# A change to a kernel

A Trainium2 kernel in raw Bass. Each change is traced through the code before it is run; then its result is given, and at the end why.

## The inputs

From the reference program:

~~~python
kernel_name = 'mk_xattn_ffn_d1_seqx_r4_61b588'
~~~

The reference program's inputs, by name, type and shape:

~~~text
x: float32 [4, 1024, 256]
ctx_1024: float32 [4, 77, 256]
fside_Bx16_0: float32 [4, 16]
L0_xattn_ln1_w: float32 [256]
L0_xattn_ln1_b: float32 [256]
L0_xattn_ln2_w: float32 [256]
L0_xattn_ln2_b: float32 [256]
L0_xattn_Wq: float32 [256, 1024]
L0_xattn_Wkv: float32 [256, 2048]
L0_xattn_Wout: float32 [1024, 256]
L0_ffn_Wr: float32 [256, 9]
L0_ffn_Wg: float32 [9, 256, 704]
L0_ffn_Wu: float32 [9, 256, 704]
L0_ffn_Wd: float32 [9, 704, 256]
~~~

## The kernel

This version passes the check below. Parts that the changes do not touch are left out, as marked.

~~~python
import math
from contextlib import ExitStack
import concourse.bass as bass
from concourse import mybir
F32 = mybir.dt.float32
F32R = mybir.dt.float32r
F16 = mybir.dt.float16
I32 = mybir.dt.int32
U32 = mybir.dt.uint32
ALU = mybir.AluOpType
ACT = mybir.ActivationFunctionType
AX_X = mybir.AxisListType.X
P = 128
B, S, D = 4, 1024, 256
M, H, DH = 77, 16, 64
INNER = H * DH
E, FI = 9, 704
KT = D // P
T = B * S // P
TB = S // P
HK = H * M
EX = E + 1
HKE = HK + EX
DE = D + EX
KC = (HK + P - 1) // P
KLAST = HK - (KC - 1) * P
PAIRS = H // 2
BM = B * M
CR = (BM + P - 1) // P
EPS = 1e-5
QK_SCALE = float(DH) ** -0.5
BATCH_ROWS = [[(max(r * P, b * M) - r * P, min(r * P + P, b * M + M) - r * P, b)
               for b in range(B) if max(r * P, b * M) < min(r * P + P, b * M + M)] for r in range(CR)]
BATCH_PARTS = [[(i0, i1, b) for r0, r1, b in rows for i0, i1 in ((r0, r1 - (r1 - r0) % 16), (r1 - (r1 - r0) % 16, r1)) if i0 < i1]
               for rows in BATCH_ROWS]
KV_PIECES = [slice(n * INNER + i * INNER // 2, n * INNER + (i + 1) * INNER // 2) for i in range(2) for n in range(2)]
# ... lines 37 to 48 stand in the diff
PT_GROUPS = [(c, min(c + 4, KC)) for c in range(0, KC, 4)]
NG = len(PT_GROUPS)
W = 256
WB = W // P
REGION = B * S + W
MAX_TILES = B * S // W
EARLY = 3
EARLY_ROWS = EARLY * W
EARLY_SEEN = 27
NP = 2 * B * S // W - EARLY
NS = 8
SINGLES_AFTER = (2, 5, 9, 12, 16, 19, 23, 26)
SEGS = 2 * E
assert EARLY_SEEN * 2 * P >= E * EARLY_ROWS
SPARE = 5 * W
ROWS = E * REGION + SPARE
GATE, TOKEN = D, D + 1
ROW = D + 2
FC = (FI + P - 1) // P
FHALF = FI - (FC - 1) * P
FULL = (FC - 1) * P
UNITS = FC // 2
GU = 2 * FI
GUCOLS = KT * GU
WCOLS = GUCOLS + FC * D
PIECES = [(n * FI, (n + 1) * FI) for n in range(2 * KT)] + [(GUCOLS, WCOLS - D), (WCOLS - D, WCOLS)]
assert FHALF * 2 == P and len(PIECES) == 2 * UNITS
UNIT_COLS = [[(2 * u * P, min(2 * u + 2, FC) * P), (FI + FHALF + 2 * u * P, min(FI + FHALF + (2 * u + 2) * P, GU))] for u in range(UNITS)]
WEIGHT_SLOTS = 3
NOTES = 3
TILES = [(WB, n - EARLY) for n in range(EARLY)]
for pair in range(NP):
    TILES.append((WB, pair))
# ... lines 82 to 96 left out
def program(nc, x, ctx_rows, fside, ln1_w, ln1_b, ln2_w, ln2_b, wq, wkv, wout, wr, wg, wu, wd, wout_turned, out):
    valmat_dram = nc.dram_tensor("valmat_dram", (B, H, M, DE), F32).ap()
    expert_in = nc.dram_tensor("expert_in", (ROWS, ROW), F32).ap()
    with ExitStack() as ctx:
        def sem(name):
            return ctx.enter_context(nc.semaphore(name))
        def sb(name, shape, dt=F32, on=ctx):
            return on.enter_context(nc.sbuf_tensor(name, shape, dt))
# ... lines 105 to 111 left out
        res1 = sb("res1", [P, WB, D], F32, late)
        late.close()
        xs = sb("xs", [P, T * D])
        wout_from = T * D - PAIRS * DE
        wout_sb = xs[:, wout_from:].rearrange("p (c n) -> p c n", c=PAIRS)
        v_from = wout_from - PAIRS * BM
        v_whole = xs[:, v_from:v_from + PAIRS * P * (CR - 1)].rearrange("p (r c n) -> p r c n", r=CR - 1, c=PAIRS)
        v_last = xs[:, v_from + PAIRS * P * (CR - 1):wout_from].rearrange("p (c n) -> p c n", c=PAIRS)
# ... lines 120 to 122 left out
        before = sb("before", [P, P], F16)
# ... lines 124 to 137 left out
        wr_sb = sb("wr_sb", [P, KT, EX])
# ... lines 139 to 149 left out
        top_slot = [sb(f"top_slot{i}", [P, 2], I32) for i in range(4)]
        rows_on = ExitStack()
        x_dev = sb("x_dev", [P, T], F32, rows_on)
        x_lack = sb("x_lack", [P, T, E], F32, rows_on)
        before_f = x_lack[:].rearrange("p t e -> p (t e)")[:, 0:P]
        x_logits = [sb(f"x_logits{i}", [P, E], F32, rows_on) for i in range(4)]
        centre = sb("centre", [P, E], F32, rows_on)
        y_stats = sb("y_stats", [P, 6], F32, rows_on)
        y_mv = sb("y_mv", [P, 2], F32, rows_on)
        y_var = sb("y_var", [P, 1], F32, rows_on)
        y_rstd = sb("y_rstd", [P, 1], F32, rows_on)
        row_min = [sb(f"row_min{i}", [P, H], F32, rows_on) for i in range(2)]
        row_sum = [sb(f"row_sum{i}", [P, H], F32, rows_on) for i in range(2)]
        row_inv = [sb(f"row_inv{i}", [P, H], F32, rows_on) for i in range(2)]
        logits = sb("logits", [P, E], F32, rows_on)
        top8 = sb("top8", [P, 8], F32, rows_on)
        top8_id = sb("top8_id", [P, 8], U32, rows_on)
        pick = sb("pick", [P, 2, E], F32, rows_on)
        picks = sb("picks", [P, E], F16, rows_on)
        picked = sb("picked", [P, 2, E], F32, rows_on)
        slot_f = sb("slot_f", [P, 2], F32, rows_on)
        seen = sb("seen", [P, E], F32, rows_on)
        top_seen = sb("top_seen", [P, 8], F32, rows_on)
        att = ExitStack()
        zn = [sb(f"zn{i}", [P, D], F32, att) for i in range(2)]
        zn_t = [[sb(f"zn_t{i}_{n}", [P, KT, P], F32R, att) for n in ("hi", "lo")] for i in range(2)]
        x_stats = sb("x_stats", [P, T, 6], F32, att)
        x_mean = sb("x_mean", [P, T], F32, att)
        x_var = sb("x_var", [P, T], F32, att)
        x_odd = sb("x_odd", [P, T], F32, att)
        x_off = sb("x_off", [P, T], F32, att)
        x_rstd = sb("x_rstd", [P, T], F32, att)
# ... lines 182 to 191 stand in the diff
        prep.close()
        keymat = [sb(f"keymat_{n}", [P, B, KT * HKE], F32R, att) for n in ("hi", "lo")]
        prep = ExitStack()
        wq_head = sb("wq_head", [P, PAIRS, 2, D], F32, prep)
        k_head = sb("k_head", [P, PAIRS, 2, BM], F32, prep)
        early = ExitStack()
        wkv_sb = sb("wkv_sb", [P, KT, 2 * INNER], F32, early)
        c_stats = sb("c_stats", [P, CR, 6], F32, early)
        c_mv = sb("c_mv", [P, CR, 2], F32, early)
        c_rstd = sb("c_rstd", [P, CR], F32, early)
        ln_rows = sb("ln_rows", [2 * KT, P], F32, early)
        side_row = sb("side_row", [1, B * H], F32, early)
        c_parts = [sb(f"c_{n}", [P, KT, BM], F32R, early) for n in ("hi", "lo")]
        ln_cols = sb("ln_cols", [P, 2, KT], F32, early)
        side = sb("side", [P, B, H], F32, early)
        side_scale = sb("side_scale", [P, B, H], F32, early)
# ... lines 208 to 213 stand in the diff
        whole = ExitStack()
        late_f = sb("late_f", [P, 2, KC, DE], F32, whole)
        whole.close()
        valmat_hi = sb("valmat_hi", [P, 2, KC, DE], F32R, att)
        whole = ExitStack()
        valmat_f = sb("valmat_f", [P, 2, KC, DE], F32, whole)
        whole.close()
        valmat_lo = sb("valmat_lo", [P, 2, KC, DE], F32R, att)
        late_st = [x[:, 1, i:i + STORE_HEADS, :] for x in (late_f, valmat_f) for i in (0, STORE_HEADS)]
        att.close()
        ffn = ExitStack()
        tok = [sb(f"tok{i}", [P, WB, ROW], F32, ffn) for i in range(2)]
        tok_t = [[sb(f"tok_t{i}_{n}", [P, KT, W], F32R, ffn) for n in ("hi", "lo")] for i in range(2)]
        sb("line_gap0", [P, 16], F32, ffn)
        wgt_hi = [sb("wgt_hi0", [P, WCOLS], F32R, ffn)]
        wgt_lo = [sb("wgt_lo0", [P, WCOLS], F32R, ffn)]
        gate_act = [sb(f"gate_act{i}", [P, 2, W], F32, ffn) for i in range(2)]
        hid_f = [sb(f"hid_f{i}", [P, 2, W], F32, ffn) for i in range(2)]
        sb("line_gap1", [P, 16], F32, ffn)
        hid = [[sb("hid0_hi", [P, FC, W], F32R, ffn), sb("hid0_lo", [P, FC, W], F32R, ffn)],
               [sb("hid1_hi", [P, FC, W], F32R, ffn), hid1_lo]]
        res = [sb("res0", [P, WB, D], F32, ffn), res1]
        tok_gate = sb("tok_gate", [P, NOTES, WB], F32, ffn)
        tok_id = sb("tok_id", [P, NOTES, WB], I32, ffn)
        wgt = sb("wgt", [P, WEIGHT_SLOTS, WCOLS], F32, ffn)
        wgt_hi.append(sb("wgt_hi1", [P, WCOLS], F32R, ffn))
        tables = ExitStack()
        count = sb("count", [P, E], F32, tables)
        tiles_of = sb("tiles_of", [P, E], F32, tables)
        tiles_upto = sb("tiles_upto", [P, E], F32, tables)
        jump = sb("jump", [P, E], F32, tables)
        past = sb("past", [P, NP, E], F32, tables)
# ... lines 246 to 293 left out
        wkv_loaded = [sem(f"wkv_loaded{i}") for i in range(len(KV_PIECES))]
        wkv_hi_made = sem("wkv_hi_made")
        wkv_split = sem("wkv_split")
        ctx_made = sem("ctx_made")
        wr_loaded = sem("wr_loaded")
        small_turned = sem("small_turned")
        small_made = sem("small_made")
        act_turned = sem("act_turned")
        dve_turned = sem("dve_turned")
        ctx_hi = sem("ctx_hi")
        ctx_split = sem("ctx_split")
        wq_loaded = sem("wq_loaded")
        wout_loaded = sem("wout_loaded")
        wout_turned_loaded = sem("wout_turned_loaded")
        wr_cols_hi = sem("wr_cols_hi")
        wr_cols_split = sem("wr_cols_split")
        small_loaded = sem("small_loaded")
        consts_zero = sem("consts_zero")
        consts_made = sem("consts_made")
        ctx_stats = sem("ctx_stats")
        ctx_rstd = sem("ctx_rstd")
        ctx_normed = sem("ctx_normed")
        ln2_loaded = sem("ln2_loaded")
        ln2_gap_made = sem("ln2_gap_made")
        wq_gap_made = sem("wq_gap_made")
        wq_scaled = sem("wq_scaled")
        wq_const_made = sem("wq_const_made")
        router_made = sem("router_made")
        x_counted = sem("x_counted")
        x_chain = sem("x_chain")
        x_lack_begun = sem("x_lack_begun")
        x_lack_made = sem("x_lack_made")
        halves_filled = sem("halves_filled")
# ... lines 327 to 332 stand in the diff
        val_moved = [sem(f"val_moved{i}") for i in range(2)]
        mat_made = sem("mat_made")
        mat_hi = sem("mat_hi")
        mat_lo = sem("mat_lo")
        val_stored = [sem(f"val_stored{i}") for i in range(STORE_BUFFERS)]
        valmat_loaded = sem("valmat_loaded")
        valmat_hi_made = sem("valmat_hi_made")
        valmat_split = sem("valmat_split")
        x_off_made = sem("x_off_made")
        zn_ready = sem("zn_ready")
        turn_done = sem("turn_done")
        turn_moved = sem("turn_moved")
        zn_split = sem("zn_split")
        scores_done = sem("scores_done")
        row_min_made = sem("row_min_made")
        exp_done = sem("exp_done")
        sum_done = sem("sum_done")
        inv_done = sem("inv_done")
        prob_ready = sem("prob_ready")
        prob_turned = sem("prob_turned")
        prob_moved = sem("prob_moved")
        prob_split = sem("prob_split")
        att_done = sem("att_done")
        att_added = sem("att_added")
        y_stats_made = sem("y_stats_made")
        y_var_made = sem("y_var_made")
        y_rstd_made = sem("y_rstd_made")
        xn_ready = sem("xn_ready")
        picks_ready = sem("picks_ready")
        ranks_done = sem("ranks_done")
        slot_ready = sem("slot_ready")
        scattered = [sem(f"scattered{i}") for i in range(4)]
        scatters_begun = sem("scatters_begun")
# ... lines 366 to 410 left out
        PREP = PREP_V + PAIRS + 1
# ... lines 412 to 450 left out
            return min(P, BM - r * P)
        def key_place(m):
            return m // KT, m % KT
        VAL_CHUNKS = [(0, 3), (3, 6), (6, KC - 1), (KC - 1, KC)]
        def val_chunk(vals, b, g):
            c0, c1 = VAL_CHUNKS[g]
            return vals[0:P if c1 < KC else KLAST, b % 2, c0:c1, :]
        def has(s, lag):
            return 0 <= s - lag < T
        def turned_chunks(c0, c1):
            return [(P, c0, c1)]
        def turned_bank(t, g, rows, m0, m1):
            return banks[0:rows, 3 + (t * NG + g) % 2, m0 * P:m1 * P].rearrange("p (c n) -> p c n", n=P)
        def val_banks(m):
            first = 2 * (m % 2) if m < SOON_VALS else 3 + 3 * (m % 2)
            return banks[:, first:first + 2, 0:DE]
        def late_vals(s):
            return range(SOON_VALS + s * LATE_VALS, min(SOON_VALS + (s + 1) * LATE_VALS, VALS))
        def result_bank(t, a):
            if t == NT - 1 and a:
                return bank[7 - t % 2][:, 0:D]
            return bank[6 + t % 2][:, a * D:(a + 1) * D]
        block = ctx.enter_context(nc.Block())
        @block.sync
        def _(sp):
            rows = ctx_rows.rearrange("b k d -> (b k) d")
            whole = (CR - 1) * P
            sp.dma_start(c_sb[:, 0:CR - 1, :], rows[0:whole].rearrange("(r p) d -> p r d", p=P)).then_inc(ctx_loaded, 16)
            sp.dma_start(c_sb[0:BM - whole, CR - 1, :], rows[whole:]).then_inc(ctx_loaded, 16)
            for i, v in enumerate((ln1_w, ln1_b)):
                sp.dma_start(ln_rows[i * KT:(i + 1) * KT, :], v.rearrange("(k p) -> k p", p=P)).then_inc(small_loaded, 16)
            sp.dma_start(side_row[:], fside.rearrange("b h -> (b h)").unsqueeze(0)).then_inc(small_loaded, 16)
# ... lines 483 to 492 stand in the diff
            def load_x(i):
                t0, t1 = X_PARTS[i]
                sp.dma_start(xs[:, t0 * D:t1 * D].rearrange("p (t d) -> p t d", d=D),
                             tokens[:, t0:t1, :]).then_inc(x_loaded[i], 16)
            load_x(0)
            load_x(1)
            def store_vals(n):
                group, r = store_place(n)
                heads = slice(group * STORE_HEADS, (group + 1) * STORE_HEADS)
                for moved in val_moved:
                    sp.wait_ge(moved, n + 1)
                for r0, r1, b in BATCH_PARTS[r]:
                    k = r * P + r0 - b * M
                    sp.dma_start(valmat_dram[b, heads, k:k + r1 - r0, :].rearrange("h k n -> k h n"),
                                 staging(n)[r0:r1]).then_inc(val_stored[n % STORE_BUFFERS], 16)
            for n in range(SOON_STORES):
                store_vals(n)
            for n in range(SOON_STORES, SOON_STORES + STORE_BUFFERS):
                sp.wait_ge(val_stored[n % STORE_BUFFERS], stored_before(n))
            def store_sums(t0, t1, stored=sums_stored):
                sp.wait_ge(att_added, t1)
                sp.dma_start(out[t0 * P:t1 * P, :].rearrange("(t p) d -> p t d", p=P),
                             xs[:, t0 * D:t1 * D].rearrange("p (t d) -> p t d", d=D)).then_inc(stored, 16)
            def load_valmat(b):
                rows = valmat_dram[b].rearrange("h k n -> (h k) n")
                sp.dma_start(valmat_f[:, b % 2, 0:KC - 1, :],
                             rows[0:(KC - 1) * P].rearrange("(c p) n -> p c n", p=P)).then_inc(valmat_loaded, 16)
                sp.dma_start(valmat_f[0:KLAST, b % 2, KC - 1, :], rows[(KC - 1) * P:]).then_inc(valmat_loaded, 16)
            load_valmat(0)
            for n in range(SOON_STORES, STORES):
                store_vals(n)
            for n in range(STORES, STORES + STORE_BUFFERS):
# ... lines 525 to 534 left out
            sp.dma_start(out[B * S:, :].rearrange("(a p) d -> p a d", p=P), blank[:, :, 0:D]).then_inc(sums_stored, 16)
# ... lines 536 to 654 left out
        def _(pool):
# ... lines 656 to 660 left out
            nc.gpsimd.memset(wr_sb[:, :, E:], 0.0).then_inc(consts_zero, 1)
            nc.gpsimd.memset(euler[:], math.e).then_inc(consts_zero, 1)
            pool.wait_ge(consts_zero, 7)
            nc.gpsimd.affine_select(out=ident[:], in_=ident[:], compare_op=ALU.not_equal, fill=1.0, base=0,
                                    pattern=[[-1, P]], channel_multiplier=1).then_inc(consts_made, 1)
            nc.gpsimd.affine_select(out=before_f, in_=ones[:], compare_op=ALU.is_gt, fill=0.0, base=0,
                                    pattern=[[1, P]], channel_multiplier=-1).then_inc(consts_made, 1)
            for to, step, n in ((expert_ids, 1, E), (region_start, REGION, E), (picks_sum, REGION // P, E), (tile_ids, 1, NP)):
                nc.gpsimd.iota(to[:], pattern=[[step, n]], base=0, channel_multiplier=0,
                               allow_small_or_imprecise_dtypes=True).then_inc(consts_made, 1)
            nc.gpsimd.iota(pair_start[:, 0:E - 1], pattern=[[REGION, E - 1]], base=0, channel_multiplier=0,
                           allow_small_or_imprecise_dtypes=True)
            nc.gpsimd.iota(pair_start[:, E - 1:E], pattern=[[REGION, 1]], base=(E - 1) * REGION - P, channel_multiplier=0,
                           allow_small_or_imprecise_dtypes=True)
            for to, first in ((tile_steps, 0), (half_steps, P)):
                nc.gpsimd.iota(to[:], pattern=[[W, MAX_TILES]], base=first, channel_multiplier=0,
                               allow_small_or_imprecise_dtypes=True).then_inc(consts_made, 1)
            for to, first, n in ((token_ids[:], 0, T), (blank[:, :, TOKEN], B * S, WB)):
                nc.gpsimd.iota(to, pattern=[[P, n]], base=first, channel_multiplier=1,
                               allow_small_or_imprecise_dtypes=True).then_inc(blank_made, 1)
            pool.wait_ge(consts_made, 2)
            nc.gpsimd.tensor_copy(before[:], before_f).then_inc(consts_made, 1)
            nc.gpsimd.tensor_copy(ones_h[:], ones[:]).then_inc(consts_made, 1)
            pool.wait_ge(ctx_stats, 1)
            nc.gpsimd.tensor_tensor(c_rstd[:], c_rstd[:], minus_half[:, 0:CR], ALU.pow).then_inc(ctx_rstd, 1)
            pool.wait_ge(ln2_loaded, 32)
            nc.gpsimd.tensor_tensor(ln2_rows[:, 1, :], ln2_rows[:, 1, :], ln2_rows[:, 0, :], ALU.subtract).then_inc(ln2_gap_made, 1)
            pool.wait_ge(wq_loaded, 16)
            pool.wait_ge(ln2_gap_made, 1)
            for c0, c1 in WQ_PARTS:
                nc.gpsimd.tensor_tensor(wq_gap[:, c0:c1, :], wq_sb[:, c0:c1, :],
                                        ln2_rows[:, 1, :].unsqueeze(1).to_broadcast([P, c1 - c0, D]), ALU.mult).then_inc(wq_gap_made, 1)
            pool.wait_ge(wq_gap_made, len(WQ_PARTS))
# ... lines 694 to 699 stand in the diff
                own = slice(b * TB, (b + 1) * TB)
                done = b * X_CHAIN
                mean, odd, var = (z[:, own] for z in (x_mean, x_odd, x_var))
                pool.wait_ge(x_counted, b + 1)
                nc.gpsimd.tensor_tensor(odd, x_stats[:, own, 4], x_stats[:, own, 1], ALU.subtract).then_inc(x_chain, 1)
                nc.gpsimd.tensor_tensor(var, x_stats[:, own, 2], x_stats[:, own, 5], ALU.add).then_inc(x_chain, 1)
                nc.gpsimd.tensor_tensor(mean, x_stats[:, own, 1], x_stats[:, own, 4], ALU.add).then_inc(x_chain, 1)
                pool.wait_ge(x_chain, done + 2)
                nc.gpsimd.tensor_tensor(odd, odd, odd, ALU.mult).then_inc(x_chain, 1)
                nc.gpsimd.tensor_scalar(var, var, 4.0 / D, None, ALU.mult).then_inc(x_chain, 1)
                pool.wait_ge(x_chain, done + 5)
                nc.gpsimd.tensor_tensor(var, var, odd, ALU.add).then_inc(x_chain, 1)
            def x_root(b, part):
                cols = slice(b * TB + part * TB // 2, b * TB + (part + 1) * TB // 2)
                done = b * X_CHAIN + 6 + 2 * part
                pool.wait_ge(x_chain, done)
                nc.gpsimd.tensor_scalar(x_var[:, cols], x_var[:, cols], (1.0 + EPS) / 4, EPS * EPS, ALU.mult, ALU.add).then_inc(x_chain, 1)
                pool.wait_ge(x_chain, done + 1)
                nc.gpsimd.tensor_tensor(x_rstd[:, cols], x_var[:, cols], minus_half[:, 0:TB // 2], ALU.pow).then_inc(x_chain, 1)
            def x_offset(b):
                own = slice(b * TB, (b + 1) * TB)
                done = b * X_CHAIN + 10
                mean, off, dev, var, rstd = (z[:, own] for z in (x_mean, x_off, x_dev, x_var, x_rstd))
                pool.wait_ge(x_chain, done)
                nc.gpsimd.tensor_tensor(off, mean, rstd, ALU.mult).then_inc(x_chain, 1)
                nc.gpsimd.tensor_tensor(dev, var, rstd, ALU.mult).then_inc(x_chain, 1)
                pool.wait_ge(x_chain, done + 2)
                nc.gpsimd.tensor_scalar(off, off, -0.5, 1.0, ALU.mult, ALU.add).then_inc(x_off_made, 1)
                nc.gpsimd.tensor_scalar(mean, mean, 0.5, None, ALU.mult).then_inc(x_chain, 1)
            def x_lacks(b):
                own = slice(b * TB, (b + 1) * TB)
                pool.wait_ge(x_chain, b * X_CHAIN + X_CHAIN)
# ... lines 732 to 747 left out
            def second_row(t, c):
                row = xn[c % 4]
                nc.gpsimd.tensor_copy(row[:, 1, 0:D], row[:, 0, 0:D]).then_inc(rows_made, 1)
# ... lines 751 to 763 left out
            def gate_sum(t, c):
                pool.wait_ge(gap_exp_done, t + 1)
                nc.gpsimd.tensor_tensor(gate_den[c % 2][:], gap_exp[c % 2][:], ones[:, 0:1], ALU.add).then_inc(gate_den_made, 1)
# ... lines 767 to 773 left out
            def y_root(t):
                pool.wait_ge(y_stats_made, t + 1)
                nc.gpsimd.tensor_tensor(y_var[:], y_mv[:, 1:2], eps[:], ALU.add).then_inc(y_var_made, 1)
# ... lines 777 to 831 left out
            def add_results(t):
                i = t % 2
                for a in range(TILES[t][0]):
                    pool.wait_ge(res_ready, BLOCKS_TO[t] + a + 1)
                    nc.gpsimd.indirect_dma_start(out, bass.IndirectOffsetOnAxis(ap=tok_id[:, t % NOTES, a:a + 1], axis=0),
                                                 res[i][:, a, :], None, compute_op=ALU.add).then_inc(added, 16)
# ... lines 838 to 846 left out
        def _(act):
# ... lines 848 to 852 left out
            nc.scalar.activation(wq_head[:].rearrange("p c i n -> p (c i) n"),
                                 ones[:, 0:1].unsqueeze(1).to_broadcast([P, H, D]), ACT.Copy, scale=1.0 / D).then_inc(halves_filled, 1)
            round_kv(range(1))
            act.wait_ge(small_made, 1)
            act.wait_ge(ctx_made, 1)
            nc.scalar.activation(c_t[:, 0, :], prep_bank(0)[:, 0:BM], ACT.Identity,
                                 bias=ln_cols[:, 1, 0:1], scale=ln_cols[:, 0, 0:1]).then_inc(act_turned, 1)
            act.wait_ge(act_turned, 1)
            nc.scalar.activation(c_parts[0][:, 0, :], c_t[:, 0, :], ACT.Copy).then_inc(ctx_hi, 1)
            act.wait_ge(dve_turned, 1)
            nc.scalar.activation(c_parts[0][:, 1, :], c_t[:, 1, :], ACT.Copy).then_inc(ctx_hi, 1)
            round_kv(range(1, len(KV_PIECES)))
            def move_values(c):
                act.wait_ge(prep_made, PREP_V + c + 1)
                src = prep_bank(PREP_V + c)
                nc.scalar.activation(v_whole[:, :, c, :], src[:, 0:(CR - 1) * P].rearrange("p (r n) -> p r n", n=P), ACT.Copy)
                nc.scalar.activation(v_last[:, c, :], src[:, (CR - 1) * P:BM], ACT.Copy).then_inc(prep_moved, 1)
            def query_consts(g):
                act.wait_ge(wq_gap_made, g + 1)
                for c in range(*WQ_PARTS[g]):
                    ins = nc.scalar.activation(wq_gap[:, c, :], wq_gap[:, c, :], ACT.Copy, scale=1.0 / D, accum_out=wq_const[:, c:c + 1])
                ins.then_inc(wq_const_made, 1)
            def query_head(c):
                g = next(i for i, (c0, c1) in enumerate(WQ_PARTS) if c < c1)
                act.wait_ge(wq_scaled, g + 1)
                act.wait_ge(wq_const_made, g + 1)
                for i in range(2):
                    rows = slice(i * DH, (i + 1) * DH)
                    ins = nc.scalar.activation(wq_head[rows, c, i, :], wq_sb[rows, c, :], ACT.Identity, bias=wq_const[rows, c:c + 1])
                ins.then_inc(heads_made, 1)
            for c in range(PAIRS):
                move_values(c)
# ... lines 885 to 899 stand in the diff
                                               wr_sb[:, k, :].unsqueeze(1).to_broadcast([P, B, EX]), ACT.Copy)
                ins.then_inc(wr_cols_hi, 1)
            def val_move(m):
                n, c = val_place(m)
                rows = context_rows(store_place(n)[1])
                act.wait_ge(val_made, m + 1)
                if n >= STORE_BUFFERS:
                    act.wait_ge(val_stored[n % STORE_BUFFERS], stored_before(n))
                nc.scalar.activation(staging(n)[0:rows, 2 * c:2 * c + 2, :], val_banks(m)[0:rows], ACT.Copy).then_inc(val_moved[m % 2], 1)
            def normed_plus_one(t, i):
                act.wait_ge(x_off_made, t // TB + 1)
                nc.scalar.activation(zn[i][:], xs[:, t * D:(t + 1) * D], ACT.Identity,
                                     bias=x_off[:, t:t + 1], scale=x_rstd[:, t:t + 1]).then_inc(zn_ready, 1)
            def turn_move(s, c):
                act.wait_ge(turn_done, s + 2)
                nc.scalar.activation(zn_t[(c + 1) % 2][0][:], bank[5][:, 0:KT * P].rearrange("p (k n) -> p k n", n=P),
                                     ACT.Copy).then_inc(turn_moved, 1)
            for m in range(MATS):
                h, k = key_place(m)
                at = k * HKE + h * M
                if m == TURN_AT:
                    turn_move(-1, -1)
                act.wait_ge(mat_made, m + 1)
                nc.scalar.activation(keymat[0][:, :, at:at + M], mat_bank(m)[:, 0:BM].rearrange("p (b k) -> p b k", b=B),
                                     ACT.Copy).then_inc(mat_hi, 1)
                if m % 2 and m < SOON_VALS:
                    val_move(m - 1)
                    if m % 4 == 1:
                        val_move(m)
                if m == SOON_VALS:
                    round_router()
                if m == X_OFF_AT:
                    normed_plus_one(0, 0)
            def softmax_exp(t, c, i):
                act.wait_ge(row_min_made, t * len(SCORE_BANKS) + i + 1)
                h0, h1 = SCORE_BANKS[i]
                for h in range(h0, h1):
                    ins = nc.scalar.activation(prob[c % 2][:, h * M:(h + 1) * M], bank[i][:, (h - h0) * M:(h - h0 + 1) * M],
                                               ACT.Exp, bias=row_min[c % 2][:, h:h + 1], scale=-1.0,
                                               accum_out=row_sum[c % 2][:, h:h + 1])
                ins.then_inc(exp_done, 1)
# ... lines 941 to 943 left out
            def prob_round(t, c, g):
                act.wait_ge(prob_turned, t * NG + (g + 1))
                c0, c1 = PT_GROUPS[g]
                for rows, m0, m1 in turned_chunks(c0, c1):
                    ins = nc.scalar.activation(prob_t[c % 2][0][0:rows, m0:m1, :],
                                               turned_bank(c, g, rows, m0 - c0, m1 - c0), ACT.Copy)
                ins.then_inc(prob_moved, 1)
# ... lines 951 to 1003 left out
            def early_round(u):
# ... lines 1005 to 1007 left out
                for c0, c1 in UNIT_COLS[u]:
                    ins = nc.scalar.activation(hi[:, :, c0:c1], src[:, :, c0:c1], ACT.Copy)
                ins.then_inc(early_hi, 1)
# ... lines 1011 to 1113 left out
        def _(pe):
# ... lines 1115 to 1125 left out
            idle(IDLE[0])
# ... lines 1127 to 1133 left out
            idle(IDLE[1])
# ... lines 1135 to 1140 left out
            def turned_keys(c):
                pe.wait_ge(wkv_split, 1 if c < PAIRS // 2 else 3)
# ... lines 1143 to 1145 left out
            def turned_values(c):
                pe.wait_ge(wkv_split, 2 if c < PAIRS // 2 else 4)
                turned_kv(fill(PREP_V + c), PAIRS + c).then_inc(prep_made, 1)
# ... lines 1149 to 1152 left out
            for c in range(4, PAIRS):
                turned_keys(c)
                turned_values(c)
            pe.wait_ge(wr_loaded, 16)
            pe.wait_ge(wout_turned_loaded, 16)
            to = fill(PREP - 1)
            for c in range(PAIRS):
                for k in range(KT):
                    nc.tensor.matmul(to[:, c * EX:(c + 1) * EX], wout_t[:, k, c * P:(c + 1) * P], wr_sb[:, k, :],
                                     start=k == 0, stop=k == KT - 1)
            for k in range(KT):
                mm = nc.tensor.matmul(to[:, PAIRS * EX:(PAIRS + 1) * EX], ones[:], wr_sb[:, k, :], start=k == 0, stop=k == KT - 1)
            mm.then_inc(router_made, 1)
            pe.wait_ge(wout_loaded, 16)
            def val(m):
                n, c = val_place(m)
                group, r = store_place(n)
                rows = context_rows(r)
                c += group * STORE_PAIRS
                if m < 2:
                    pe.wait_ge(prep_moved, PREP)
                else:
                    pe.wait_ge(val_moved[m % 2], (m - 2) // 2 + 1)
                for i in range(2):
                    half = slice(i * DH, (i + 1) * DH)
                    mm = nc.tensor.matmul(val_banks(m)[0:rows, i, :], v_t[r][half, c, :], wout_sb[half, c, :],
                                          start=True, stop=True)
                mm.then_inc(val_made, 1)
            def turn(s, c):
                if c >= 0:
                    pe.wait_ge(turn_moved, s + 1)
                    pe.wait_ge(zn_split, s + 1)
                pe.wait_ge(zn_ready, s + 2)
                for k in range(KT):
                    mm = nc.tensor.transpose(bank[5][:, k * P:(k + 1) * P], zn[(c + 1) % 2][:, k * P:(k + 1) * P], ident[:])
                mm.then_inc(turn_done, 1)
            for m in range(MATS):
                h, k = key_place(m)
# ... lines 1191 to 1197 stand in the diff
                    for moved in val_moved:
                        pe.wait_ge(moved, SOON_VALS // 2)
                if m >= 4:
                    pe.wait_ge(mat_lo, m - 3)
                nc.tensor.matmul(mat_bank(m)[:, 0:BM], wq_head[:, h // 2, h % 2, k * P:(k + 1) * P], k_head[:, h // 2, h % 2, :],
                                 start=True, stop=True).then_inc(mat_made, 1)
                if m % 2 and m < SOON_VALS:
                    val(m - 1)
                    val(m)
            def scores(s, c, i):
                h0, h1 = SCORE_BANKS[i]
                cols = (h1 - h0) * M + (EX if h1 == H else 0)
                for k in range(KT):
                    at = k * HKE + h0 * M
                    mm = product(bank[i][:, 0:cols], [z[:, k, :] for z in zn_t[c % 2]],
                                 [z[:, s // TB, at:at + cols] for z in keymat], k == 0, k == KT - 1)
                return mm
            def turn_probs(t, c, g):
                c0, c1 = PT_GROUPS[g]
                if c * NG + g >= 2:
                    pe.wait_ge(prob_split, t * NG + (g - 1))
                for m in range(c0, c1):
                    n = P if m < KC - 1 else KLAST
                    mm = nc.tensor.transpose(bank[3 + (c * NG + g) % 2][0:n, (m - c0) * P:(m - c0 + 1) * P],
                                             prob[c % 2][:, m * P:m * P + n], ident[:])
                mm.then_inc(prob_turned, 1)
            def tok_turn(t):
                i, blocks = t % 2, TILES[t][0]
                pe.wait_ge(*tokens_loaded(t))
                if t > 1:
                    pe.wait_ge(tok_split, t - 1)
                    if not is_pair(t - 2):
# ... lines 1230 to 1324 left out
            def single_gate_up(t):
# ... lines 1326 to 1329 left out
                for n in range(3):
                    if n != 1:
                        unit_free(t, n // 2)
                    cols = slice(n * 512, min(n * 512 + 512, GU))
# ... lines 1334 to 1408 left out
        def _(dve):
# ... lines 1410 to 1421 left out
            nc.vector.tensor_scalar(c_rstd[:], c_mv[:, :, 1], EPS, None, ALU.add).then_inc(ctx_stats, 1)
# ... lines 1423 to 1426 left out
            for r in range(CR):
                rows = context_rows(r)
                ins = nc.vector.tensor_scalar(c_sb[0:rows, r, :], c_sb[0:rows, r, :], c_mv[0:rows, r, 0:1], c_rstd[0:rows, r:r + 1],
                                              ALU.subtract, ALU.mult)
            ins.then_inc(ctx_normed, 1)
# ... lines 1432 to 1439 left out
            nc.vector.tensor_scalar(c_t[:, 1, :], prep_bank(1)[:, 0:BM], ln_cols[:, 0, 1:2], ln_cols[:, 1, 1:2],
                                    ALU.mult, ALU.add).then_inc(dve_turned, 1)
# ... lines 1442 to 1448 left out
            nc.vector.tensor_scalar(side_scale[:], side[:], 1.0, -QK_SCALE, ALU.add, ALU.mult)
            nc.vector.tensor_scalar(side_shift[:], side[:], -QK_SCALE, None, ALU.mult)
            settle()
            for c in range(PAIRS):
                dve.wait_ge(keys_made, c + 1)
                for i in range(2):
                    own = slice(i * DH, (i + 1) * DH)
                    other = slice((1 - i) * DH, (2 - i) * DH)
                    keys = bank[4 + c % 4][own, 0:BM].rearrange("p (b k) -> p b k", b=B)
                    for rows, by in ((own, side_scale), (other, side_shift)):
                        ins = nc.vector.tensor_tensor(k_head[rows, c, i, :].rearrange("p (b k) -> p b k", b=B), keys,
                                                      by[own, :, 2 * c + i].unsqueeze(2).to_broadcast([DH, B, M]), ALU.mult)
                ins.then_inc(keys_moved, 1)
# ... lines 1462 to 1468 left out
            def token_stats(t0, t1):
                for t in range(t0, t1):
                    dve.wait_ge(x_loaded[next(i for i, part in enumerate(X_PARTS) if t < part[1])], 16)
                    ins = nc.vector.bn_stats(x_stats[:, t, :], xs[:, t * D:(t + 1) * D])
                if t1 % TB == 0:
                    ins.then_inc(x_counted, 1)
# ... lines 1475 to 1496 left out
            for m in range(X_OFF_AT, MATS):
                if m == X_OFF_AT:
                    dve.wait_ge(wr_cols_hi, 1)
                    for k in range(KT):
                        hi, lo = (z[:, :, k * HKE + HK:(k + 1) * HKE] for z in keymat)
                        ins = nc.vector.tensor_tensor(lo, wr_sb[:, k, :].unsqueeze(1).to_broadcast([P, B, EX]), hi.bitcast(F32),
                                                      ALU.subtract)
                    ins.then_inc(wr_cols_split, 1)
# ... lines 1505 to 1511 left out
            def prob_rest(t, c, g):
                c0, c1 = PT_GROUPS[g]
                dve.wait_ge(prob_moved, t * NG + (g + 1))
                for rows, m0, m1 in turned_chunks(c0, c1):
                    hi, lo = (p[0:rows, m0:m1, :] for p in prob_t[c % 2])
                    ins = nc.vector.tensor_tensor(lo, turned_bank(c, g, rows, m0 - c0, m1 - c0), hi.bitcast(F32), ALU.subtract)
                ins.then_inc(prob_split, 1)
            def add_attention(t):
                dve.wait_ge(att_done, t + 1)
                row = xs[:, bass.ds(t * D, D)]
                nc.vector.tensor_tensor(row, row, bank[6][:, 0:D], ALU.add)
# ... lines 1523 to 1526 left out
            def normalise(t, c):
# ... lines 1528 to 1530 left out
                nc.vector.tensor_scalar(xn[c % 4][:, 0, 0:D], xs[:, bass.ds(t * D, D)], y_mv[:, 0:1], y_rstd[:],
# ... lines 1532 to 1547 left out
            def all_logits(t, c):
# ... lines 1549 to 1552 left out
                nc.vector.tensor_tensor(logits[:], bank[6][:, D:D + E], centre[:], ALU.subtract).then_inc(att_added, 1)
# ... lines 1554 to 1559 left out
            def route():
# ... lines 1561 to 1564 left out
                nc.vector.tensor_tensor(picks[:], pick[:, 0, :], pick[:, 1, :], ALU.add).then_inc(picks_ready, 1)
# ... lines 1566 to 1574 left out
            def allot(t, c):
                dve.wait_ge(ranks_done, t + 1)
                nc.vector.tensor_tensor(picked[:], pick[:], bank[7][:, 16:16 + E].unsqueeze(1).to_broadcast([P, 2, E]), ALU.mult)
                nc.vector.tensor_tensor(picks_sum[:], picks_sum[:], picks[:], ALU.add)
                settle()
                nc.vector.tensor_reduce(slot_f[:], picked[:], AX_X, ALU.add)
# ... lines 1581 to 1643 left out
            def table_counts():
                nc.vector.scalar_tensor_tensor(out=rows_end[:], in0=most[:], scalar=-float(EARLY_ROWS), in1=next_row[:],
                                               op0=ALU.mult, op1=ALU.add)
# ... lines 1647 to 1650 left out
            def tiles_over(rows, steps, to):
# ... lines 1652 to 1654 left out
                nc.vector.tensor_reduce(to[:], tile_used[:], AX_X, ALU.add)
                settle()
            def table_tiles():
                tiles_over(pair_rows, half_steps, tiles_of)
                nc.vector.tensor_tensor_scan(tiles_upto[:], ones[:, 0:E], tiles_of[:], 0.0, ALU.mult, ALU.add)
                nc.vector.tensor_scalar(jump[:], tiles_of[:], -float(W), float(REGION), ALU.mult, ALU.add)
                settle()
            def table_experts():
# ... lines 1663 to 1665 left out
                nc.vector.tensor_reduce(table_f[:, 0, :], past[:], AX_X, ALU.add)
# ... lines 1667 to 1671 left out
            def table_rows():
                nc.vector.tensor_reduce(table_f[:, 1, :], past[:], AX_X, ALU.add)
                nc.vector.tensor_copy(tile_table[:, 0, :], expert_f[:])
                settle()
                nc.vector.scalar_tensor_tensor(out=shifted[0:1, :], in0=shifted[0:1, :], scalar=float(EARLY_ROWS), in1=table_f[0:1, 1, :],
                                               op0=ALU.mult, op1=ALU.add)
                settle()
                nc.vector.scalar_tensor_tensor(out=tile_table[0:1, 1, :], in0=tile_ids[0:1, :], scalar=float(W), in1=shifted[0:1, :],
                                               op0=ALU.mult, op1=ALU.add).then_inc(table_ready, 1)
            def table_slots():
# ... lines 1682 to 1684 left out
                nc.vector.tensor_tensor_scan(rank[:], ones[:, 0:NP], changed[:], 0.0, ALU.mult, ALU.add)
# ... lines 1686 to 1690 left out
                nc.vector.tensor_tensor(rank[:], rank[:], turns[:, 0, :], ALU.add)
                settle()
                nc.vector.tensor_tensor(tile_table[:, 2, :], rank[:], turns[:, 1, :], ALU.add).then_inc(fresh_ready, 1)
            def single_segments():
# ... lines 1695 to 1697 left out
                nc.vector.scalar_tensor_tensor(out=start_row[:], in0=most[:], scalar=float(EARLY_ROWS), in1=region_start[:],
                                               op0=ALU.mult, op1=ALU.add)
# ... lines 1700 to 1704 left out
                nc.vector.scalar_tensor_tensor(out=seg_start[:, 0:E], in0=tiles_of[:], scalar=float(W), in1=start_row[:],
                                               op0=ALU.mult, op1=ALU.add)
# ... lines 1707 to 1712 left out
                nc.vector.scalar_tensor_tensor(out=seg_start[:, E:SEGS], in0=seg_len[:, E:], scalar=-float(P), in1=seg_start[:, 0:E],
                                               op0=ALU.mult, op1=ALU.add)
                nc.vector.tensor_tensor_scan(seg_upto[:], ones[:, 0:SEGS], seg_len[:], 0.0, ALU.mult, ALU.add)
                settle()
            def single_rows():
                nc.vector.scalar_tensor_tensor(out=seg_jump[:], in0=seg_len[:], scalar=-float(P), in1=seg_start[:, 1:], op0=ALU.mult, op1=ALU.add)
# ... lines 1719 to 1724 left out
                nc.vector.tensor_reduce(single_f[:, 0, :], single_used, AX_X, ALU.add)
                nc.vector.tensor_tensor(single_past, single_past, seg_jump[:].unsqueeze(1).to_broadcast([P, NS, SEGS]), ALU.mult)
                settle()
                nc.vector.tensor_reduce(single_f[:, 1, :], single_past, AX_X, ALU.add)
                nc.vector.tensor_copy(single_table[:, 0, :], single_f[:, 0, :])
                settle()
                nc.vector.tensor_scalar(single_f[:, 1, :], single_f[:, 1, :], seg_start[:, 0:1], None, ALU.add)
                settle()
                nc.vector.scalar_tensor_tensor(out=single_table[:, 1, :], in0=tile_ids[:, 0:NS], scalar=float(P), in1=single_f[:, 1, :],
                                               op0=ALU.mult, op1=ALU.add).then_inc(singles_ready, 1)
            def zero_pads(i):
                return nc.vector.memset(down_of(wgt_lo[i])[FHALF:P, FC - 1, :].bitcast(U32), 0)
            def early_rest(u):
                dve.wait_ge(early_hi, u + 1)
                hi, lo, src = (gate_up_of(w) for w in (wgt_hi[0], wgt_lo[0], spare_wgt))
                for c0, c1 in UNIT_COLS[u]:
                    ins = nc.vector.tensor_tensor(lo[:, :, c0:c1], src[:, :, c0:c1], hi[:, :, c0:c1].bitcast(F32), ALU.subtract)
                ins.then_inc(early_split, 1)
# ... lines 1743 to 1898 left out
def kernel(**inputs):
# ... lines 1900 to 1904 left out
    for name in _INS:
        a = inputs[name]
        if name == "L0_xattn_Wq":
            a = a.T.reshape(PAIRS, P, D).transpose(1, 0, 2)
# ... lines 1909 to 1914 left out
    args.append(nc.dram_tensor("result", (B * S + W, D), F32, kind="ExternalOutput").ap())
    program(nc, *args)
    r = run_bass_kernel_spmd(nc, [arrays], core_ids=[0])
    return r.results[0]["result"][:B * S].reshape(B, S, D)
~~~

## The check

Each version is built for the chip and then run in the instruction-level simulator with its race detector on. The run must end, and the outputs must be finite and agree with the reference within bounds. A version can fail by a data race, a semaphore race, a deadlock, NaN or inf, wrong values, a read of memory that it has not written, or a refusal by the build. The simulator fills memory that was never written with NaN and refuses most reads of bytes that still belong to an earlier tile.

## Change 1, to the kernel above

~~~diff
--- before.py
+++ after.py
@@ -37,12 +37,13 @@
 X_PARTS = [(0, TB), (TB, TB + 6), (TB + 6, 2 * TB), (2 * TB, 3 * TB), (3 * TB, T)]
 WQ_PARTS = [(0, PAIRS // 2), (PAIRS // 2, PAIRS)]
 CONST_AT = (3, 5)
+POOL_HEADS = 2
 STATS_DONE = 4
 VALS_FROM = 4
 STORE_HEADS = 4
 STORE_BUFFERS = 4
 LATE_VALS = 4
-IDLE = (24, 28)
+IDLE = (31, 28)
 POOL_GAPS = 2
 HEADS_IN_BANK = 512 // M
 SCORE_BANKS = [(h, min(h + HEADS_IN_BANK, H)) for h in range(0, H, HEADS_IN_BANK)]
@@ -182,10 +183,8 @@
         prep = ExitStack()
         wkv_hi = sb("wkv_hi", [P, KT, 2 * INNER], F32R, prep)
         wkv_lo = sb("wkv_lo", [P, KT, 2 * INNER], F32R, prep)
-        wq_sb = sb("wq_sb", [P, PAIRS, D], F32, prep)
         wq_gap = sb("wq_gap", [P, PAIRS, D], F32, prep)
         ln2_rows = sb("ln2_rows", [P, 2, D], F32, prep)
-        wq_const = sb("wq_const", [P, PAIRS], F32, prep)
         c_sb = sb("c_sb", [P, CR, D], F32, prep)
         c_t = sb("c_t", [P, KT, BM], F32, prep)
         wout_t = sb("wout_t", [P, KT, INNER], F32, prep)
@@ -208,6 +207,8 @@
         side_shift = sb("side_shift", [P, B, H], F32, early)
         early.close()
         val_st = [sb(f"val_st{i}", [P, STORE_HEADS, DE], F32, prep) for i in range(STORE_BUFFERS)]
+        wq_sb = sb("wq_sb", [P, PAIRS, D], F32, prep)
+        wq_const = sb("wq_const", [P, PAIRS], F32, prep)
         prep.close()
         prob = [sb(f"prob{i}", [P, HK], F32, att) for i in range(2)]
         prob_t = [[sb(f"prob_t{i}_{n}", [P, KC, P], F32R, att) for n in ("hi", "lo")] for i in range(2)]
@@ -327,6 +328,7 @@
         prep_made = sem("prep_made")
         prep_moved = sem("prep_moved")
         heads_made = sem("heads_made")
+        pool_heads_made = sem("pool_heads_made")
         keys_made = sem("keys_made")
         keys_moved = sem("keys_moved")
         val_made = sem("val_made")
@@ -483,10 +485,10 @@
             for i, cols in enumerate(KV_PIECES):
                 sp.dma_start(wkv_sb[:, :, cols], wkv.rearrange("(k p) n -> p k n", p=P)[:, :, cols]
                              ).then_inc(wkv_loaded[i], 16)
+            sp.dma_start(wr_sb[:, :, 0:E], wr.rearrange("(k p) e -> p k e", p=P)).then_inc(wr_loaded, 16)
+            sp.dma_start(wq_sb[:], wq).then_inc(wq_loaded, 16)
             for i, v in enumerate((ln2_w, ln2_b)):
                 sp.dma_start(ln2_rows[:, i, :], v.unsqueeze(0).to_broadcast([P, D])).then_inc(ln2_loaded, 16)
-            sp.dma_start(wr_sb[:, :, 0:E], wr.rearrange("(k p) e -> p k e", p=P)).then_inc(wr_loaded, 16)
-            sp.dma_start(wq_sb[:], wq).then_inc(wq_loaded, 16)
             sp.dma_start(wout_t[:], wout_turned.rearrange("(k p) c -> p k c", p=P)).then_inc(wout_turned_loaded, 16)
             sp.dma_start(wout_sb[:, :, 0:D], wout.rearrange("(c p) n -> p c n", p=P)).then_inc(wout_loaded, 16)
             tokens = x.rearrange("b (t p) d -> p (b t) d", p=P)
@@ -694,6 +696,14 @@
             for c0, c1 in WQ_PARTS:
                 nc.gpsimd.tensor_tensor(wq_sb[:, c0:c1, :], wq_sb[:, c0:c1, :],
                                         ln2_rows[:, 0, :].unsqueeze(1).to_broadcast([P, c1 - c0, D]), ALU.mult).then_inc(wq_scaled, 1)
+            pool.wait_ge(wq_scaled, len(WQ_PARTS))
+            pool.wait_ge(wq_const_made, len(WQ_PARTS))
+            pool.wait_ge(halves_filled, 1)
+            for c in range(POOL_HEADS, PAIRS):
+                for i in range(2):
+                    rows = slice(i * DH, (i + 1) * DH)
+                    ins = nc.gpsimd.tensor_scalar(wq_head[rows, c, i, :], wq_sb[rows, c, :], wq_const[rows, c:c + 1], None, ALU.add)
+                ins.then_inc(pool_heads_made, 1)
             pool.wait_ge(consts_made, 10)
             X_CHAIN = 13
             def x_variance(b):
@@ -885,15 +895,14 @@
                 if c in CONST_AT:
                     query_consts(CONST_AT.index(c))
             act.wait_ge(halves_filled, 1)
-            for c in range(PAIRS // 2):
+            for c in range(POOL_HEADS):
                 query_head(c)
             act.wait_ge(router_made, 1)
             nc.scalar.activation(wr_sum[:], router_bank[:, PAIRS * EX:(PAIRS + 1) * EX], ACT.Copy)
             nc.scalar.activation(wout_sb[:, :, D:], router_bank[:, 0:PAIRS * EX].rearrange("p (c e) -> p c e", e=EX), ACT.Copy
                                  ).then_inc(prep_moved, 1)
-            for c in range(PAIRS // 2, PAIRS):
-                query_head(c)
-            act.wait_ge(heads_made, PAIRS)
+            act.wait_ge(heads_made, POOL_HEADS)
+            act.wait_ge(pool_heads_made, PAIRS - POOL_HEADS)
             def round_router():
                 for k in range(KT):
                     ins = nc.scalar.activation(keymat[0][:, :, k * HKE + HK:(k + 1) * HKE],
@@ -1191,7 +1200,10 @@
                 if m < 4:
                     pe.wait_ge(keys_moved, PAIRS - 3 + m)
                 if m % 4 == 0:
-                    pe.wait_ge(heads_made, m // 4 + 1)
+                    if m // 4 < POOL_HEADS:
+                        pe.wait_ge(heads_made, m // 4 + 1)
+                    else:
+                        pe.wait_ge(pool_heads_made, m // 4 + 1 - POOL_HEADS)
                 if m == TURN_AT:
                     pe.wait_ge(mat_lo, TURN_AT - 3)
                     turn(-1, -1)
~~~

### Trace

1. Hunks in order.
- Constants: `POOL_HEADS = 2` is added, and `IDLE` goes from (24, 28) to (31, 28), used by `idle(IDLE[0])` on PE.
- First `prep`: `wq_sb` (P, 8, 256 F32) and `wq_const` leave it.
- Second `prep`: both are allocated after `val_st`.
- A semaphore `pool_heads_made` is added.
- SP: the `ln2_rows` loads now follow the `wr_sb` and `wq_sb` loads.
- Pool: three waits are added, then 6 x 2 `tensor_scalar` adds into `wq_head`, incrementing `pool_heads_made`.
- ACT: `query_head` runs for c = 0, 1 only, and the final waits are `heads_made` 2 and `pool_heads_made` 6.
- PE: the head wait before each group of four matrices is split between the two semaphores.

2. `IDLE`. `idle` has a left-out body. Only a repeat count changes in what is printed, and no printed semaphore target depends on it.

3. Head waits on PE. D = 256 and KT = 2, so `h, k = key_place(m)` gives h = m // 2 and c = h // 2 = m // 4. With m = 0 the wait is `heads_made` >= 1, and with m = 4 it is 2, which ACT's c = 0, 1 supply. With m = 8, 8//4 + 1 - 2 = 1, which is Pool's c = 2. With m = 28 the wait is 6, Pool's c = 7. Could Pool's increments arrive out of order? All come from one engine, and each says its own pair is complete. An instruction on rows 64..127 runs on cores 4-7 and one on rows 0..63 on cores 0-3, however, and the increment sits on the i = 1 instruction only. Does it cover i = 0? The Trainium skill ("GPSIMD Engine Reference") says an instruction completes when all eight cores signal, idle ones included, and that a core takes instructions in order. Cores 0-3 must therefore have passed i = 0 to signal i = 1. This one holds.

4. Operands of the new Pool instruction. `wq_head[rows, c, i, :]`, `wq_sb[rows, c, :]` and `wq_const[rows, c:c+1]` are SBUF F32 tensors starting at the same partition, 0 or 64, with `ALU.add`. No PSUM is involved. The value wq + const equals ACT's Identity with bias, so the arithmetic agrees.

5. Waits before them. `wq_scaled` >= 2 covers Pool's own scaling. `wq_const_made` >= 2 comes from `query_consts(0)` and `(1)` after c = 3 and c = 5. `halves_filled` >= 1 covers the ACT fill of `wq_head`. Is there a cycle? ACT's `query_consts` waits for `wq_gap_made`, which Pool issues before its new wait. `move_values(c)` waits for `prep_made` from PE, which needs `wkv_split` and the context. The context needs `ctx_rstd`, issued by Pool earlier. ACT later waits for `pool_heads_made` 6, and Pool by then needs nothing from ACT past c = 5. The printed lines show no cycle.

6. Load order on SP. `ln2_loaded` still counts 32 and has its own semaphore, as do `wr_loaded` and `wq_loaded`. Pool waits for both before the gap product. Reordering changes time only.

7. First `prep` after the removal. `wkv_hi` and `wkv_lo` take 16384 bytes each, so `wq_gap` now begins at 32768 and ends at 40960. `keymat` hi is 4 x 2 x 1242 x 4 = 39744 bytes and lo follows to 79488, so everything from `wq_gap` to `wout_t` (ending near 56736) still lies under `keymat`. Who frees `wq_gap`? ACT's accumulating activations do, and ACT writes `keymat[0]` only after `pool_heads_made` 6, which follows `wq_const_made` 2. `wout_t` is read by PE before `router_made`, which ACT waits for. That overlay is guarded.

8. New place of `wq_sb`. After `keymat`, the second `prep` holds `wq_head` (16384) and `k_head` (8 x 2 x 308 x 4 = 19712). Call the next address Q. The `early` stack starts at Q, with offsets as follows:
- `wkv_sb`: 2 x 2048 x 4 = 16384, so 0..16384.
- `c_stats` 72, `c_mv` 24, `c_rstd` 12: up to 16492.
- `ln_rows` 512: up to 17004.
- `side_row` 4 x 16 x 4 = 256: up to 17260.
- `c_parts` hi 2 x 308 x 4 = 2464: up to 19724; lo up to 22188.
- `ln_cols` 16, `side`, `side_scale`, `side_shift` 256 each: up to 22972.

`early.close()` returns to Q. `val_st` is 4 buffers of 4 x 266 x 4 = 4256, total 17024, so 0..17024. `wq_sb` then occupies 17024..25216. Small padding of the tiny tensors would move these edges by some tens of bytes, not by the thousands that overlap. `wq_sb` therefore shares its bytes with both `c_parts`, `ln_cols`, `side`, `side_scale` and `side_shift`.

9. Does anything order the two uses? The writer of `wq_sb` is `sp.dma_start(wq_sb[:], wq).then_inc(wq_loaded, 16)`. Before it SP issues only the context, `ln_rows`, `side_row`, `wkv_sb` and `wr_sb` loads, with no `wait_ge` among the printed lines. ACT writes `c_parts[0][:, 0, :]` after `small_made`, `ctx_made` and `act_turned` and never waits for `wq_loaded`. Its only relation to SP is through `ctx_loaded`, `small_loaded` and the `wkv` pieces, and a completed earlier load says nothing about the later `wq_sb` one. DMA and ACT thus write the same bytes with no order.

10. Following it on. The `c_parts` are operands of the key and value products on PE, and `side_scale` and `side_shift` are read by DVE for `k_head`. Pool meanwhile runs `wq_gap` from `wq_sb` and scales `wq_sb` in place, after `wq_loaded` and `ln2_gap_made`. Pool's write to c = 0..7 rewrites offsets 17024..25216 while PE reads `c_parts` at 17260..22188. No wait on `prep_made` or `keys_moved` stands in front of it. This is a second unordered pair, and it can damage keys, values or query weights.

11. Could the stack not reuse addresses? The kernel relies on reuse: `late_f` is closed and `valmat_hi` follows, and `val_st` itself stands over `early`. The overlap stands.

12. Later overlays. Counted from the end of `keymat`, `prob` and `prob_t` take 30336, and `valmat_f` begins at 51616. `wq_sb` at 36096 + 17024 = 53120 lies under it. The valmat load waits for the stored values, which follow ACT's `pool_heads_made` wait, so this side is ordered.

13. Weighing. Counts, operands and the hand-over of heads hold. The moved `wq_sb` lies over live `early` tensors, and its load and in-place scaling are not ordered with their writers and readers on any schedule. The race detector should meet this before values are compared. The forecast is a data race between the `wq_sb` load and the `early` tensors.

Verdict before the run: it fails with a data race (chance of passing: 5 in 100).

### Result

The version failed with a data race.

~~~text
RaceCondition: Single-core race (core 0)
WRITE(wq_sb) without proper synchronization with prior op READ(side_row) which is PE instruction #2, but this WRITE is only synchronized with PE instructions through #0. The current op is SDMA packets on HWDGE queue of SP (qSPDynamicHW) engines 0,1,2,3,4,5,6,7,8,9,10,11,12,13,14,15 (#10 on engine 0).
Prior Instruction I-10710 :  PE Matmult out=[dt.float32@banks_set+1152:[[4096, 128], [1, 64]]] in=[dt.float32@side_row_set:[[64, 1], [1, 64]], dt.float32@ones_set:[[128, 1], [1, 128]]] start_tensor_calc=True stop_tensor_calc=True tile_size=(32, 128) tile_position=(0, 0)  update:S[small_turned]++1
Current Instruction I-62 :  SP DMACopy out=[dt.float32@wq_sb_set:[[2048, 128], [1, 2048]]] in=[dt.float32@in_L0_xattn_Wq_set:[[2048, 128], [1, 2048]]] queue=qSPDynamicHW mode=Copy oob_is_err=True cce_op=AluOpType.bypass single_packet=False ant_dge_precooked=True  update:S[wq_loaded]+=16
~~~

## Trying a fix

Steps 8 and 9 found this fault. The message meets it at `side_row` (offset 17004 to 17260): the load I-62 into `wq_sb`, from 17024, has no order with matmul I-10710. Allocation in the first `prep` removes the overlap, and ACT's `pool_heads_made` wait guards the later `keymat` writes.

~~~diff
--- before.py
+++ after.py
@@ -184,6 +184,8 @@
         wkv_hi = sb("wkv_hi", [P, KT, 2 * INNER], F32R, prep)
         wkv_lo = sb("wkv_lo", [P, KT, 2 * INNER], F32R, prep)
+        wq_sb = sb("wq_sb", [P, PAIRS, D], F32, prep)
         wq_gap = sb("wq_gap", [P, PAIRS, D], F32, prep)
         ln2_rows = sb("ln2_rows", [P, 2, D], F32, prep)
+        wq_const = sb("wq_const", [P, PAIRS], F32, prep)
         c_sb = sb("c_sb", [P, CR, D], F32, prep)
         c_t = sb("c_t", [P, KT, BM], F32, prep)
@@ -208,6 +210,4 @@
         early.close()
         val_st = [sb(f"val_st{i}", [P, STORE_HEADS, DE], F32, prep) for i in range(STORE_BUFFERS)]
-        wq_sb = sb("wq_sb", [P, PAIRS, D], F32, prep)
-        wq_const = sb("wq_const", [P, PAIRS], F32, prep)
         prep.close()
         prob = [sb(f"prob{i}", [P, HK], F32, att) for i in range(2)]
~~~

The space layout is again that of the passing kernel, so the load needs no new wait against `early`. The new Pool readers of `wq_sb` and `wq_const` end before ACT writes `keymat[0]`, through `pool_heads_made` 6, and DVE's low parts likely follow `mat_hi`. Pool heads, load order and `IDLE` stay. The remaining risk is a second fault in the head hand-over or in left-out lines; the counts 2 and 6 agree, which makes a pass likely. Chance of passing: 84 in 100.

The patched version passed the check.

The pass confirms that the placement in the first `prep` cures the fault: no bytes are shared with `early`, and no wait was added. The patched version was not run on a chip. It gives up only the two allocation moves, so ACT's wait on `pool_heads_made` must stay in front of `keymat`. That DVE's low parts follow `mat_hi` was a guess at left-out lines.

## Why change 1 failed

The rule, from the code, is that a closed stack gives its bytes to the next allocation, so a load into those bytes must be ordered against the uses of the closed stack's tensors that lie there, here after the last of them. Before the change `wq_sb` stood in the first `prep`, in bytes that `keymat` takes over, with `early` above them.

A chip is exposed too. No wait holds this load back.

The trace in hindsight. Steps 8 and 9 decided it: the byte sum and the missing wait on SP. Step 8's list of shared tensors, "`c_parts`, `ln_cols`, `side`, `side_scale` and `side_shift`", is incomplete: by its own offsets `side_row` is hit as well. Step 3 is false in "rows 64..127 runs on cores 4-7": the cores count from the operand's start partition, so both halves run on cores 0-3; its conclusion survives. The pass bears out, in the simulator, the hand-over of heads and the waits of steps 3 and 5. Step 10's Pool scaling over `c_parts` was a real second overlap, and the patched version lacks it. Step 2 rested on the left-out body of `idle`.

To carry over. When a tensor moves to a place after a closed allocation stack, add up its byte range against every tensor of that stack, small ones included, and find what orders its first write, by a load or by an engine, after the last uses of those it overlaps, or its last uses before their first writes.
